# A change to a kernel

A Trainium2 kernel in raw Bass. Each change is traced through the code before it is run; then its result is given, and at the end why.

## The inputs

From the reference program:

~~~python
kernel_name = 'mk_adaln_ffn_d1_seqx_r2_4e4282'
~~~

The reference program's inputs, by name, type and shape:

~~~text
x: float32 [8, 512, 512]
cond_256: float32 [8, 128]
L0_cond_q_right: float32 [4, 128]
L0_cond_spectral_gate: float32 [1, 1, 1, 128]
L0_ffn_gate_w: float32 [8, 512]
L0_ffn_w1: float32 [8, 512, 512]
L0_ffn_w2: float32 [8, 512, 512]
~~~

## The kernel

This version passes the check below. Parts that the changes do not touch are left out, as marked.

~~~python
import numpy as np
from contextlib import ExitStack
import concourse.bass as bass
from concourse import mybir
FP32 = mybir.dt.float32
F32R = mybir.dt.float32r
FP16 = mybir.dt.float16
U32 = mybir.dt.uint32
I32 = mybir.dt.int32
ALU = mybir.AluOpType
ACT = mybir.ActivationFunctionType
AX = mybir.AxisListType
P = 128
B, T_SEQ, D = 8, 512, 512
N = B * T_SEQ
NT = N // P
E, F = 8, 512
CAP = N // E
C4 = D // P
F4 = F // P
S4 = CAP // P
TG = 512
NG = N // TG
TPG = TG // P
CHUNKS = ((0, 12), (12, 24), (24, 28), (28, 32))
GW = 32
XRING = 4
KV, KA = 4, 3
KT = KV + KA
ROUNDS = 8
TC = P // E
KEY_MID = 0.5
NA, NB = 32, 16
SPARE = CAP
NEPS = 1e-8
THRESHOLD = 0.9
KEY_ULP = 2.0 ** -24
FILLED = -6144.0
EMPTY = 8192.0
CF, NCF = {}, 0
for _name, _width in (("ident", P), ("sel", E), ("join", E), ("ranks", E), ("signA", 16), ("signB", 16), ("octet", NA), ("spare", S4), ("start", KT), ("need", KT),
                      ("step", ROUNDS * KT), ("offset", ROUNDS * KT)):
    CF[_name] = (NCF, NCF + _width)
    NCF += _width
CH, NCH = {}, 0
for _name, _width in (("tok", NT), ("iota", NA * NT), ("spread", P), ("ones", P), ("chunks", P), ("lower", P)):
    CH[_name] = (NCH, NCH + _width)
    NCH += _width
QA, QB, QG = 13, 29, 45
NQ = QG + E * C4
SA = [[1, -1, -1, -1], [1, 1, -1, 1], [1, 1, 1, -1], [1, -1, 1, 1]]
SB = [[1, 1, 1, 1], [-1, 1, -1, 1], [-1, 1, 1, -1], [-1, -1, 1, 1]]
def build(nc, xt_d, x_d, small_d, w1_d, w2_d, cf_d, ch_d, out_d):
    probs_d = nc.dram_tensor("probs_scratch", (N * E, 1), FP32, kind="Internal").ap()
    ctx = ExitStack()
    with ctx:
        ctx.enter_context(nc.allow_low_precision(reason="counts up to 256 are exact in float16"))
        def sb(name, shape, dt=FP32):
            return ctx.enter_context(nc.sbuf_tensor(name, shape, dt))
        def sem(name):
            return ctx.enter_context(nc.semaphore(name))
        cf = sb("cf", [P, NCF])
        ch = sb("ch", [P, NCH], FP16)
        small = sb("small", [P, NQ])
        cfv = lambda k: cf[:, CF[k][0]:CF[k][1]]
# ... lines 66 to 73 left out
        gfold = sb("gfold", [P, C4, GW])
        region = sb("region", [P, XRING * C4 * TG])
        xt = region[:, :].rearrange("p (r c n) -> p r c n", r=XRING, c=C4)
# ... lines 77 to 107 left out
        gath = sb("gath", [P, E, S4], U32)
# ... lines 109 to 114 left out
        w2h = [sb(f"w2h{i}", [P, F4, D], F32R) for i in range(2)]
        w2l = [sb(f"w2l{i}", [P, F4, D], F32R) for i in range(2)]
        xg = sb("xg", [P, S4, D])
        xh = sb("xh", [P, C4, CAP], F32R)
        xl = sb("xl", [P, C4, CAP], F32R)
        hf = sb("hf", [P, 2, CAP])
        hh = sb("hh", [P, F4, CAP], F32R)
        hl = sb("hl", [P, F4, CAP], F32R)
        score = sb("score", [P, 2, S4])
        ysb = sb("ysb", [P, S4, D])
        before = xg[:, 0:2, :].rearrange("p s d -> p (s d)").rearrange("p (t e f) -> p t e f", e=E, f=E)
        mass = xg[:, 2:4, :].rearrange("p s d -> p (s d)").rearrange("p (t e f) -> p t e f", e=E, f=E)
        parts = hf
        diag = ysb[:, :, :].rearrange("p s d -> p (s d)").rearrange("p (q c) -> p q c", c=P)
        bank = [ctx.enter_context(nc.psum_tensor(f"bank{i}", [P, 512], FP32)) for i in range(8)]
        xbank, hbank, ybank = bank[0:2], bank[2:4], bank[4:6]
        ubank, vbank = bank[6], bank[7]
        pbank, lbank, rbank = bank[1:3], [bank[i] for i in (0, 3, 5, 6)], bank[4]
        fbank, kbank, cbank, obank = lbank, bank[7], bank[1:3], bank[5]
        small_in, cf_in, ch_in = sem("small_in"), sem("cf_in"), sem("ch_in")
        xt_in = [sem(f"xt_in{i}") for i in range(XRING)]
        w1_in = [sem(f"w1_in{i}") for i in range(2)]
        w2_in = sem("w2_in")
        out_base, probs_out = sem("out_base"), sem("probs_out")
        squares, roots = sem("squares"), sem("roots")
        rot_ready, diag_ready, fold_mm = sem("rot_ready"), sem("diag_ready"), sem("fold_mm")
        gate_folded, parts_mm, parts_ev, logits_mm = sem("gate_folded"), sem("parts_mm"), sem("parts_ev"), sem("logits_mm")
        dve_step = sem("dve_step")
        centred, exped, prob_ready = sem("centred"), sem("exped"), sem("prob_ready")
        lev_ready, lev_mm = sem("lev_ready"), sem("lev_mm")
        key_ready, key_mm = sem("key_ready"), sem("key_mm")
        thr_ready, cnt_v, cnt_a, cnt_mm = sem("thr_ready"), sem("cnt_v"), sem("cnt_a"), sem("cnt_mm")
        base_ready, tb_mm = sem("base_ready"), sem("tb_mm")
        incl_ready, off_mm = sem("incl_ready"), sem("off_mm")
        hot_ready, u_mm, u_ev, v_mm, slots_ready = (sem(n) for n in ("hot_ready", "u_mm", "u_ev", "v_mm", "slots_ready"))
        xg_in = sem("xg_in")
        score_in = [sem(f"score_in{i}") for i in range(2)]
        xt_mm, x_hi, x_lo = sem("xt_mm"), sem("x_hi"), sem("x_lo")
        w1_rot, w1_hi, w1_lo = sem("w1_rot"), sem("w1_hi"), sem("w1_lo")
        w2_hi, w2_lo = sem("w2_hi"), sem("w2_lo")
        h_mm, h_act, h_hi, h_lo = sem("h_mm"), sem("h_act"), sem("h_hi"), sem("h_lo")
        y_mm, y_ev = sem("y_mm"), sem("y_ev")
# ... lines 157 to 159 left out
        def _(sp):
            sp.dma_start(small[:, :], small_d).then_inc(small_in, 16)
            def load_x(g):
                if g >= XRING:
                    sp.wait_ge(parts_mm, g - XRING + 1)
                sp.dma_start(xt[:, g % XRING], xt_d[g]).then_inc(xt_in[g % XRING], 16)
            def load_w1(e):
                if e >= 2:
                    sp.wait_ge(w1_rot, C4 * (e - 1))
                sp.dma_start(w1raw[:, e % 2], w1_d[e]).then_inc(w1_in[e % 2], 16)
            def load_w2(e):
                if e >= 1:
                    sp.wait_ge(w2_lo, e)
                sp.dma_start(w2raw[:, :, :], w2_d[e]).then_inc(w2_in, 16)
            sp.dma_start(cf[:, :], cf_d).then_inc(cf_in, 16)
            for g in range(NG // 2):
                load_x(g)
            sp.dma_start(ch[:, :], ch_d).then_inc(ch_in, 16)
            for g in range(NG // 2, NG):
                load_x(g)
            load_w1(0)
            load_w1(1)
            load_w2(0)
            sp.dma_start(out_d[0:N, :], x_d).then_inc(out_base, 16)
            sp.dma_start(out_d[N:N + SPARE, :], x_d[0:SPARE, :]).then_inc(out_base, 16)
            sp.wait_ge(prob_ready, len(CHUNKS))
            sp.dma_start(probs_d.rearrange("(p n) o -> p (n o)", p=P),
                         prob[:, :, :].rearrange("p t e -> p (t e)")).then_inc(probs_out, 16)
            for e in range(1, E):
                load_w2(e)
                if e + 1 < E:
                    load_w1(e + 1)
            for s in range(S4):
                sp.wait_ge(added[s], 16 * E)
        @block.gpsimd
        def _(pool):
            def gather(e):
                pool.wait_ge(slots_ready, e + 1)
                if e >= 1:
                    pool.wait_ge(xt_mm, C4 * e)
                for s in range(S4):
                    pool.indirect_dma_start(xg[:, s, :], None, x_d,
                                            bass.IndirectOffsetOnAxis(gath[:, e, s:s + 1], 0)).then_inc(xg_in, 16)
                for s in range(S4):
                    pool.indirect_dma_start(score[:, e % 2, s:s + 1], None, probs_d,
                                            bass.IndirectOffsetOnAxis(pidx[:, e, s:s + 1], 0)).then_inc(score_in[e % 2], 16)
            def scatter(e):
                for s in range(S4):
                    if e >= 1:
                        pool.wait_ge(added[s], 16 * e)
                for s in range(S4):
                    pool.wait_ge(y_ev, S4 * e + s + 1)
                    pool.indirect_dma_start(out_d, bass.IndirectOffsetOnAxis(scat[:, e, s:s + 1], 0),
                                            ysb[:, s, :], None, compute_op=ALU.add).then_inc(added[s], 16)
            pool.wait_ge(probs_out, 16)
            gather(0)
            for e in range(E):
                if e + 1 < E:
                    gather(e + 1)
                if e == 0:
                    pool.wait_ge(out_base, 32)
                scatter(e)
        @block.scalar
        def _(act):
            act.wait_ge(squares, 1)
            nc.scalar.activation(nrm[:, 4:6], nrm[:, 2:4], ACT.Sqrt).then_inc(roots, 1)
            def w1_high(e, j):
                act.wait_ge(w1_rot, C4 * e + j + 1)
                if e >= 2:
                    act.wait_ge(h_mm, F4 * (e - 1))
                nc.scalar.activation(w1h[e % 2][:, j, :], w1rot[:, j, :], ACT.Copy).then_inc(w1_hi, 1)
            def w2_high(e):
                act.wait_ge(w2_in, 16 * (e + 1))
                if e >= 2:
                    act.wait_ge(y_mm, S4 * (e - 1))
                nc.scalar.activation(w2h[e % 2][:, :, :], w2raw[:, :, :], ACT.Copy).then_inc(w2_hi, 1)
            def x_high(e):
                for j in range(C4):
                    act.wait_ge(xt_mm, C4 * e + j + 1)
                    nc.scalar.activation(xh[:, j, :], xbank[j % 2][:, :], ACT.Copy).then_inc(x_hi, 1)
            def hidden(e, f):
                n = F4 * e + f
                act.wait_ge(h_mm, n + 1)
                if n >= 2:
                    act.wait_ge(h_lo, n - 1)
                nc.scalar.activation(hf[:, n % 2, :], hbank[n % 2][:, :], ACT.Gelu).then_inc(h_act, 1)
                act.wait_ge(h_act, n + 1)
                if e >= 1:
                    act.wait_ge(y_mm, S4 * e)
                nc.scalar.activation(hh[:, f, :], hf[:, n % 2, :], ACT.Copy).then_inc(h_hi, 1)
            def y_out(e, s):
                n = S4 * e + s
                act.wait_ge(y_mm, n + 1)
                if s == 0:
                    act.wait_ge(score_in[e % 2], 16 * S4 * (e // 2 + 1))
                if e >= 1:
                    act.wait_ge(added[s], 16 * e)
                nc.scalar.activation(ysb[:, s, :], ybank[n % 2][:, :], ACT.Copy,
                                     scale=score[:, e % 2, s:s + 1]).then_inc(y_ev, 1)
            act.wait_ge(rot_ready, 1)
            for q in range(16):
                last = nc.scalar.activation(diag[:, q, :], cfv("ident"), ACT.Copy,
                                            scale=rot[:, q // 4, q % 4:q % 4 + 1])
            last.then_inc(diag_ready, 1)
            def part_out(g):
                act.wait_ge(parts_mm, g + 1)
                if g >= 2:
                    act.wait_ge(logits_mm, g - 1)
                nc.scalar.activation(parts[:, g % 2, :], pbank[g % 2][:, :], ACT.Copy).then_inc(parts_ev, 1)
            def exp(c):
                lo, hi = CHUNKS[c]
                act.wait_ge(centred, c + 1)
                nc.scalar.activation(cent[:, lo:hi], cent[:, lo:hi], ACT.Exp).then_inc(exped, 1)
            def w1_folded(j):
                act.wait_ge(fold_mm, j + 1)
                nc.scalar.activation(w1rot[:, j, :], fbank[j][:, :], ACT.Copy).then_inc(w1_rot, 1)
            g = 0
            for c, (_, hi) in enumerate(CHUNKS):
# ... lines 278 to 285 left out
            for r in range(ROUNDS):
                act.wait_ge(thr_ready, r + 1)
                if r >= 2:
                    act.wait_ge(cnt_mm, r - 1)
                for k in range(KV, KT):
                    last = nc.scalar.activation(hits[:, k, :], keys[:, :], ACT.Sign, bias=thr[:, r % 2, k:k + 1],
                                                accum_out=cnt[:, r % 2, k:k + 1])
                last.then_inc(cnt_a, 1)
                if r == ROUNDS // 2:
                    w1_folded(2)
                    w1_high(0, 2)
            w1_folded(3)
            w1_high(0, 3)
            w2_high(0)
            x_high(0)
            for e in range(E):
                for f in range(F4):
                    hidden(e, f)
                if e + 1 < E:
                    for j in range(C4 - 1):
                        w1_high(e + 1, j)
                    x_high(e + 1)
                    w1_high(e + 1, C4 - 1)
                y_out(e, 0)
                if e + 1 < E:
                    w2_high(e + 1)
                for s in range(1, S4):
                    y_out(e, s)
        @block.vector
        def _(dve):
            steps = [0]
            def then(ins):
                steps[0] += 1
                ins.then_inc(dve_step, 1)
                dve.wait_ge(dve_step, steps[0])
            def rotate_w1(e, j):
                if j == 0:
                    dve.wait_ge(w1_in[e % 2], 16 * (e // 2 + 1))
                    if e >= 1:
                        dve.wait_ge(w1_lo, e)
                dst = w1rot[:, j, :]
                then(nc.vector.tensor_scalar(dst, w1raw[:, e % 2, 0, :], rot[:, j, 0:1], None, ALU.mult))
                for i in range(1, C4):
                    ins = nc.vector.scalar_tensor_tensor(dst, w1raw[:, e % 2, i, :], rot[:, j, i:i + 1], dst,
                                                         ALU.mult, ALU.add)
                    if i < C4 - 1:
                        then(ins)
                ins.then_inc(w1_rot, 1)
            def w1_low(e):
                dve.wait_ge(w1_hi, C4 * (e + 1))
                nc.vector.tensor_tensor(w1l[e % 2][:, :, :], w1rot[:, :, :], w1h[e % 2][:, :, :].bitcast(FP32),
                                        ALU.subtract).then_inc(w1_lo, 1)
            def w2_low(e):
                dve.wait_ge(w2_hi, e + 1)
                nc.vector.tensor_tensor(w2l[e % 2][:, :, :], w2raw[:, :, :], w2h[e % 2][:, :, :].bitcast(FP32),
                                        ALU.subtract).then_inc(w2_lo, 1)
            def x_low(e):
                for j in range(C4):
                    dve.wait_ge(x_hi, C4 * e + j + 1)
                    nc.vector.tensor_tensor(xl[:, j, :], xbank[j % 2][:, :], xh[:, j, :].bitcast(FP32),
                                            ALU.subtract).then_inc(x_lo, 1)
            def h_low(e, f):
                n = F4 * e + f
                dve.wait_ge(h_hi, n + 1)
                nc.vector.tensor_tensor(hl[:, f, :], hf[:, n % 2, :], hh[:, f, :].bitcast(FP32),
                                        ALU.subtract).then_inc(h_lo, 1)
            def one_hots(e):
                if e >= 1:
                    dve.wait_ge(u_mm, e)
                iota = chv("iota").rearrange("p (a t) -> p a t", t=NT)
                nc.vector.tensor_tensor(hotA[:, :, :], ab[:, e, 0, :].unsqueeze(1).to_broadcast([P, NA, NT]),
                                        iota, ALU.is_equal)
                then(nc.vector.tensor_tensor(hotB[:, NB:, :], ab[:, e, 1, :].unsqueeze(1).to_broadcast([P, NB, NT]),
                                             iota[:, 0:NB, :], ALU.is_equal))
                nc.vector.tensor_tensor(hotB[:, 0:NB, :], hotB[:, NB:, :],
                                        chv("tok").unsqueeze(1).to_broadcast([P, NB, NT]), ALU.mult).then_inc(hot_ready, 1)
            def table_rows(e):
                dve.wait_ge(u_mm, e + 1)
                nc.vector.tensor_copy(tabU[:, :], ubank[0:2 * NB, 0:NA]).then_inc(u_ev, 1)
            def slot_tables(e):
                dve.wait_ge(v_mm, e + 1)
                then(nc.vector.tensor_tensor(tabV[:, :], vbank[:, 0:NA], cfv("octet"), ALU.mult))
                then(nc.vector.tensor_reduce(tabf[:, :], tabV[:, :].rearrange("p (g c) -> p c g", c=S4), AX.X, ALU.add))
                nc.vector.scalar_tensor_tensor(scat[:, e, :], tabf[:, :], EMPTY, cfv("spare"), ALU.add, ALU.min)
                then(nc.vector.tensor_scalar(tabV[:, 0:S4], tabf[:, :], EMPTY, float(N - 1), ALU.add, ALU.min))
                nc.vector.tensor_scalar(pidx[:, e, :], tabV[:, 0:S4], float(E), float(e), ALU.mult, ALU.add)
                nc.vector.tensor_copy(gath[:, e, :], tabV[:, 0:S4]).then_inc(slots_ready, 1)
            def places(e0, e1):
                w = e1 - e0
                flat = lambda x: x[:, e0:e1].rearrange("p e m t -> p (e m t)")
                for m, op in enumerate((ALU.is_gt, ALU.is_equal)):
                    ins = nc.vector.tensor_tensor(mask[:, e0:e1, m, :].rearrange("p e t -> p t e"), key[:, :, e0:e1],
                                                  tb[:, e0:e1].unsqueeze(1).to_broadcast([P, NT, w]), op)
                then(ins)
                nc.vector.tensor_tensor_scan(flat(incl), seg[:, 0:w * 2 * NT], flat(mask), 0.0, ALU.mult,
                                             ALU.add).then_inc(incl_ready, 1)
                dve.wait_ge(off_mm, 1 if e0 == 0 else 2)
                low = obank[:, 0:2 * w].rearrange("p (e m) -> p e m", m=2)
                tot = obank[:, 2 * w:4 * w].rearrange("p (e m) -> p e m", m=2)
                then(nc.vector.tensor_scalar(off[:, e0:e1, :], low, 1.0 + 2 * N, None, ALU.subtract))
                then(nc.vector.tensor_tensor(off[:, e0:e1, 1:2], off[:, e0:e1, 1:2], tot[:, :, 0:1], ALU.add))
                then(nc.vector.tensor_tensor(pos[:, e0:e1], incl[:, e0:e1],
                                             off[:, e0:e1, :].unsqueeze(3).to_broadcast([P, w, 2, NT]), ALU.add))
                then(nc.vector.tensor_tensor(flat(pos), flat(pos), flat(mask), ALU.mult))
                then(nc.vector.scalar_tensor_tensor(posi[:, e0:e1], pos[:, e0:e1, 0, :], 2.0 * N, pos[:, e0:e1, 1, :],
                                                    ALU.add, ALU.add))
                nc.vector.tensor_scalar(pab[:, e0:e1, 0, :], posi[:, e0:e1], 4, None, ALU.logical_shift_right)
                then(nc.vector.tensor_scalar(pab[:, e0:e1, 1, :], posi[:, e0:e1], NB - 1, None, ALU.bitwise_and))
                then(nc.vector.tensor_copy(flat(ab), flat(pab)))
# ... lines 395 to 398 left out
            then(nc.vector.tensor_reduce(nrm[:, 1:2], sq[:, 8:12], AX.X, ALU.add))
            nc.vector.tensor_scalar(nrm[:, 2:4], nrm[:, 0:2], NEPS, None, ALU.add).then_inc(squares, 1)
            dve.wait_ge(cf_in, 16)
            nc.vector.tensor_tensor(facA[:, :, :].rearrange("p i k -> p (i k)"), small[:, QA:QB], cfv("signA"), ALU.mult)
            then(nc.vector.tensor_tensor(facB[:, :, :].rearrange("p j k -> p (j k)"), small[:, QB:QG], cfv("signB"), ALU.mult))
            then(nc.vector.tensor_tensor(ham[:, :, :, :], facA[:, :, :].unsqueeze(1).to_broadcast([P, 4, 4, 4]),
                                         facB[:, :, :].unsqueeze(2).to_broadcast([P, 4, 4, 4]), ALU.mult))
            nc.vector.tensor_reduce(rot[:, :, :], ham[:, :, :, :], AX.X, ALU.add)
            dve.wait_ge(roots, 1)
            then(nc.vector.reciprocal(nrm[:, 6:8], nrm[:, 4:6]))
            then(nc.vector.tensor_tensor(nrm[:, 6:8], nrm[:, 6:8], nrm[:, 2:4], ALU.mult))
# ... lines 410 to 412 left out
            then(nc.vector.tensor_scalar(nrm[:, 10:11], nrm[:, 9:10], small[:, 12:13], 4.0, ALU.mult, ALU.mult))
            nc.vector.tensor_scalar(rot[:, :, :], rot[:, :, :], nrm[:, 10:11], None, ALU.mult).then_inc(rot_ready, 1)
            dve.wait_ge(rot_ready, 1)
            gw = small[:, QG:NQ].rearrange("p (e c) -> p e c", c=C4)
            then(nc.vector.tensor_tensor(gprod[:, :, :, :], rot[:, :, :].unsqueeze(2).to_broadcast([P, C4, E, C4]),
                                         gw.unsqueeze(1).to_broadcast([P, C4, E, C4]), ALU.mult))
            nc.vector.tensor_reduce(gfold[:, :, 0:E], gprod[:, :, :, :], AX.X, ALU.add).then_inc(gate_folded, 1)
            nc.vector.memset(seg[:, :], 1.0)
            then(nc.vector.memset(before, 0.0))
            nc.vector.memset(seg[:, :].rearrange("p (g t) -> p g t", t=NT)[:, :, 0:1], 0.0)
            def route(c):
                lo, hi = CHUNKS[c]
                w = hi - lo
                sl = slice(lo, hi)
                logits = lbank[c][:, 0:w * E].rearrange("p (t e) -> p t e", e=E)
                bef, mas = before[:, 0:w], mass[:, 0:w]
                wide = lambda a: a.unsqueeze(2).to_broadcast([P, w, E])
                dve.wait_ge(logits_mm, hi // TPG)
                then(nc.vector.tensor_reduce(rmax[:, sl], logits, AX.X, ALU.max))
                nc.vector.tensor_tensor(cent[:, sl], logits, wide(rmax[:, sl]), ALU.subtract).then_inc(centred, 1)
                dve.wait_ge(exped, c + 1)
                then(nc.vector.tensor_reduce(rsum[:, sl], cent[:, sl], AX.X, ALU.add))
                then(nc.vector.reciprocal(rsum[:, sl], rsum[:, sl]))
                nc.vector.tensor_tensor(prob[:, sl], cent[:, sl], wide(rsum[:, sl]), ALU.mult).then_inc(prob_ready, 1)
                dve.wait_ge(prob_ready, c + 1)
                for e in range(E):
                    for f0, f1, op in ((0, e, ALU.is_ge), (e + 1, E, ALU.is_gt)):
# ... lines 440 to 472 left out
            for r in range(ROUNDS):
# ... lines 474 to 476 left out
                if r >= 2:
                    dve.wait_ge(cnt_mm, r - 1)
                for k in range(KV):
                    last = nc.vector.tensor_scalar(hits[:, k, :], keys[:, :], thr[:, now, k:k + 1], None, ALU.is_ge, ALU.add,
                                                   accum_out=cnt[:, now, k:k + 1])
                last.then_inc(cnt_v, 1)
                dve.wait_ge(cnt_mm, r + 1)
                then(nc.vector.scalar_tensor_tensor(passed[:, :], cbank[now][:, 0:KT], 0.0, cfv("need"), ALU.add,
                                                    ALU.is_ge, accum_out=best[:, :]))
# ... lines 486 to 492 left out
            ins.then_inc(base_ready, 1)
            dve.wait_ge(tb_mm, 1)
            then(nc.vector.tensor_copy(tb[:, :], kbank[:, 0:E]))
            places(0, 1)
            one_hots(0)
            table_rows(0)
            slot_tables(0)
            w1_low(0)
            places(1, E)
            x_low(0)
            one_hots(1)
            for e in range(E):
                more = e + 1 < E
                w2_low(e)
                if 1 <= e < E - 2:
                    one_hots(e + 2)
                for f in range(F4):
                    if more and f >= 1:
                        rotate_w1(e + 1, f - 1)
                    h_low(e, f)
                    if e == 0 and f == 0:
                        table_rows(1)
                    if e == 0 and f == 1:
                        slot_tables(1)
                if e == 0:
                    one_hots(2)
                if more:
                    x_low(e + 1)
                if e + 2 < E:
                    table_rows(e + 2)
                if more:
                    rotate_w1(e + 1, C4 - 1)
                    w1_low(e + 1)
                if e + 2 < E:
                    slot_tables(e + 2)
        @block.tensor
        def _(pe):
            ident = cfv("ident")
            def slot_rows(e):
                pe.wait_ge(hot_ready, e + 1)
                if e >= 1:
                    pe.wait_ge(u_ev, e)
                for t in range(NT):
                    last = nc.tensor.matmul(ubank[0:2 * NB, 0:NA], hotB[:, :, t], hotA[:, :, t],
                                            start=(t == 0), stop=(t == NT - 1))
                last.then_inc(u_mm, 1)
            def slot_spread(e):
                pe.wait_ge(u_ev, e + 1)
                if e >= 1:
                    pe.wait_ge(slots_ready, e)
                nc.tensor.matmul(vbank[:, 0:NA], chv("spread")[0:2 * NB, :], tabU[:, :],
                                 start=True, stop=True).then_inc(v_mm, 1)
            def transpose_x(e):
                pe.wait_ge(xg_in, 16 * S4 * (e + 1))
                for j in range(C4):
                    n = C4 * e + j
                    if n >= 2:
                        pe.wait_ge(x_lo, n - 1)
                    for s in range(S4):
                        last = nc.tensor.transpose(xbank[j % 2][:, s * P:(s + 1) * P], xg[:, s, j * P:(j + 1) * P], ident)
                    last.then_inc(xt_mm, 1)
            def split_product(dst, ah, al, bh, bl, first, last):
                nc.tensor.matmul(dst, ah, bh, start=first, stop=False)
                nc.tensor.matmul(dst, ah, bl, start=False, stop=False)
                return nc.tensor.matmul(dst, al, bh, start=False, stop=last)
            def layer1(e, f):
                if f == 0:
                    pe.wait_ge(w1_lo, e + 1)
                n = F4 * e + f
                if n >= 2:
                    pe.wait_ge(h_act, n - 1)
                fs = slice(f * P, (f + 1) * P)
                for j in range(C4):
                    if f == 0:
                        pe.wait_ge(x_lo, C4 * e + j + 1)
                    last = split_product(hbank[n % 2][:, :], w1h[e % 2][:, j, fs], w1l[e % 2][:, j, fs],
                                         xh[:, j, :], xl[:, j, :], j == 0, j == C4 - 1)
                last.then_inc(h_mm, 1)
            def layer2(e, blocks):
                pe.wait_ge(w2_lo, e + 1)
                pe.wait_ge(h_lo, F4 * (e + 1))
                for s in blocks:
                    n = S4 * e + s
                    if n >= 2:
                        pe.wait_ge(y_ev, n - 1)
                    ss = slice(s * P, (s + 1) * P)
                    for f in range(F4):
                        last = split_product(ybank[n % 2][:, :], hh[:, f, ss], hl[:, f, ss],
                                             w2h[e % 2][:, f, :], w2l[e % 2][:, f, :], f == 0, f == F4 - 1)
                    last.then_inc(y_mm, 1)
            def gate_parts(g):
                pe.wait_ge(xt_in[g % XRING], 16 * (g // XRING + 1))
                if g >= 2:
                    pe.wait_ge(parts_ev, g - 1)
                for j in range(C4):
                    last = nc.tensor.matmul(pbank[g % 2][j * GW:(j + 1) * GW, :], gfold[:, j, :], xt[:, g % XRING, j, :],
                                            start=True, stop=True)
                last.then_inc(parts_mm, 1)
            def join_parts(g):
                pe.wait_ge(parts_ev, g + 1)
                c = next(c for c, (lo, hi) in enumerate(CHUNKS) if lo <= g * TPG < hi)
                for u in range(TPG):
                    t = g * TPG + u - CHUNKS[c][0]
                    last = nc.tensor.matmul(lbank[c][:, t * E:(t + 1) * E], parts[:, g % 2, u * P:(u + 1) * P], cfv("join"),
                                            start=True, stop=True)
                last.then_inc(logits_mm, 1)
            def count_ranks(c):
                pe.wait_ge(lev_ready, c + 1)
                for t in range(*CHUNKS[c]):
                    last = nc.tensor.matmul(rbank[:, 0:E * E], chv("ones"), lev[:, t].rearrange("p r e -> p (r e)"),
                                            start=(t == 0), stop=(t == NT - 1))
                if c == len(CHUNKS) - 1:
                    last.then_inc(lev_mm, 1)
            def fold(j, i):
                term = nc.tensor.matmul(fbank[j][:, :], diag[:, j * C4 + i, :], w1raw[:, 0, i, :],
                                        start=(i == 0), stop=(i == C4 - 1))
                if i == C4 - 1:
                    term.then_inc(fold_mm, 1)
            pe.wait_ge(gate_folded, 1)
            for g in range(NG):
                gate_parts(g)
                if g == 0:
                    pe.wait_ge(cf_in, 16)
                else:
                    join_parts(g - 1)
                if g == 5:
                    pe.wait_ge(ch_in, 16)
                    count_ranks(0)
            join_parts(NG - 1)
            count_ranks(1)
            pe.wait_ge(diag_ready, 1)
            pe.wait_ge(w1_in[0], 16)
            pe.wait_ge(centred, len(CHUNKS))
            for i in range(C4):
                fold(0, i)
            count_ranks(2)
            for i in range(C4):
                fold(1, i)
            count_ranks(3)
            pe.wait_ge(cf_in, 16)
            pe.wait_ge(key_ready, 1)
            for c in range(NT // TC):
                last = nc.tensor.transpose(kbank[:, c * P:(c + 1) * P],
                                           key[:, c * TC:(c + 1) * TC, :].rearrange("p t e -> p (t e)"), ident)
            last.then_inc(key_mm, 1)
            for r in range(ROUNDS):
                fold(2 + r // C4, r % C4)
                pe.wait_ge(cnt_v, r + 1)
                pe.wait_ge(cnt_a, r + 1)
                nc.tensor.matmul(cbank[r % 2][:, 0:KT], chv("chunks"), cnt[:, r % 2, :],
                                 start=True, stop=True).then_inc(cnt_mm, 1)
            pe.wait_ge(base_ready, 1)
            nc.tensor.matmul(kbank[:, 0:E], base[:, ROUNDS % 2, 0:1].to_broadcast([P, P]), cfv("sel"),
                             start=True, stop=True).then_inc(tb_mm, 1)
            def count_before(n, e0, e1):
                pe.wait_ge(incl_ready, n + 1)
                ends = incl[:, e0:e1, :, NT - 1].rearrange("p e m -> p (e m)")
                w = 2 * (e1 - e0)
                nc.tensor.matmul(obank[:, 0:w], chv("lower"), ends, start=True, stop=True)
                nc.tensor.matmul(obank[:, w:2 * w], chv("ones"), ends, start=True, stop=True).then_inc(off_mm, 1)
            pe.wait_ge(w1_rot, C4)
            count_before(0, 0, 1)
            slot_rows(0)
            slot_spread(0)
            count_before(1, 1, E)
            transpose_x(0)
            for e in range(E):
                layer1(e, 0)
                if e == 0:
                    slot_rows(1)
                layer1(e, 1)
                if e == 0:
                    slot_spread(1)
                layer1(e, 2)
                layer1(e, 3)
                if e + 1 < E:
                    transpose_x(e + 1)
                if e + 2 < E:
                    slot_rows(e + 2)
                layer2(e, range(S4 // 2))
                if e + 2 < E:
                    slot_spread(e + 2)
                layer2(e, range(S4 // 2, S4))
def shape_constants():
    p = np.arange(P)
    cf = np.zeros((P, NCF), np.float32)
    ch = np.zeros((P, NCH), np.float16)
    cf[:, slice(*CF["ident"])] = np.eye(P)
    cf[:, slice(*CF["sel"])] = p[:, None] == np.arange(E)[None]
    cf[:, slice(*CF["join"])] = p[:, None] % GW == np.arange(E)[None]
    cf[:, slice(*CF["ranks"])] = np.arange(1, E + 1)[None]
    cf[:, slice(*CF["signA"])] = np.ravel(SA)[None]
    cf[:, slice(*CF["signB"])] = np.ravel(np.transpose(SB))[None]
    k = np.arange(KT)
    act = k >= KV
    sign = np.where(act, -1.0, 1.0)
    cf[:, slice(*CF["start"])] = -KEY_MID * sign
    cf[:, slice(*CF["need"])] = np.where(act, 2.0 * CAP - N, CAP)
    for r in range(ROUNDS):
        step = float(KT + 1) ** -(r + 1)
        cf[:, CF["step"][0] + r * KT:CF["step"][0] + (r + 1) * KT] = sign * step
        cf[:, CF["offset"][0] + r * KT:CF["offset"][0] + (r + 1) * KT] = sign * ((k + 1) * step - act * KEY_ULP / 2)
    cf[:, slice(*CF["octet"])] = np.arange(NA)[None] // S4 == p[:, None] % (P // NB)
    cf[:, slice(*CF["spare"])] = N + p[:, None] * S4 + np.arange(S4)[None]
    ch[:, slice(*CH["tok"])] = np.arange(NT)[None] + p[:, None] * NT - N // 2
    ch[:, slice(*CH["iota"])] = np.repeat(np.arange(NA), NT)[None]
    b_of_p = p // (P // NB)
    spread = np.zeros((P, P))
    for b in range(NB):
        spread[b] = b_of_p == b
        spread[NB + b] = (b_of_p == b) * FILLED
    ch[:, slice(*CH["spread"])] = spread
    ch[:, slice(*CH["ones"])] = 1
    ch[:, slice(*CH["chunks"])] = p[:, None] % E == p[None] % E
    ch[:, slice(*CH["lower"])] = p[:, None] < p[None]
    return cf, ch
def kernel(x, cond_256, L0_cond_q_right, L0_cond_spectral_gate, L0_ffn_gate_w, L0_ffn_w1, L0_ffn_w2):
# ... lines 710 to 712 left out
    xt = np.ascontiguousarray(rows.reshape(P, NG, TPG, C4, P).transpose(1, 4, 3, 2, 0)).reshape(NG, P, C4, TG)
# ... lines 714 to 720 left out
    cf, ch = shape_constants()
    nc = bacc.Bacc("TRN2", target_bir_lowering=False, num_devices=1)
    arrays, aps = {}, []
    for name, a in (("xt", xt), ("x", rows), ("small", small), ("w1", w1), ("w2", w2), ("cf", cf), ("ch", ch)):
        arrays[f"in_{name}"] = a
        aps.append(nc.dram_tensor(f"in_{name}", a.shape, mybir.dt.from_np(a.dtype), kind="ExternalInput").ap())
    out = nc.dram_tensor("out", (N + SPARE, D), FP32, kind="ExternalOutput").ap()
# ... lines 728 to 731 left out
~~~

## The check

Each version is built for the chip and then run in the instruction-level simulator with its race detector on. The run must end, and the outputs must be finite and agree with the reference within bounds. A version can fail by a data race, a semaphore race, a deadlock, NaN or inf, wrong values, a read of memory that it has not written, or a refusal by the build. The simulator fills memory that was never written with NaN and refuses most reads of bytes that still belong to an earlier tile. The race detector takes semaphore waits and drains, with what follows from them, as order. Queue order serves between TensorE's matmuls and transposes, except in the row-tile case below; on another engine it does not order a compute instruction's write after an earlier compute instruction's read, whatever the distance. It also counts as data races, when nothing orders them, two engines on one PSUM bank and 32-partition quadrant, reads included; two matmuls from different row tiles of one tiling mode into one bank and quadrant; and two Pool instructions in which different Q7 cores both read or both write the same 16 partitions, the cores being counted from each operand's start partition. A wait on an engine's compute instruction covers its earlier compute instructions. Most reads of SBUF or PSUM bytes last written under another tensor's name are refused, padding included.

## Change 1, to the kernel above

~~~diff
--- before.py
+++ after.py
@@ -22,7 +22,7 @@
 TG = 512
 NG = N // TG
 TPG = TG // P
-CHUNKS = ((0, 12), (12, 24), (24, 28), (28, 32))
+CHUNKS = ((0, 12), (12, 24), (24, 32))
 GW = 32
 XRING = 4
 KV, KA = 4, 3
@@ -38,7 +38,7 @@
 FILLED = -6144.0
 EMPTY = 8192.0
 CF, NCF = {}, 0
-for _name, _width in (("ident", P), ("sel", E), ("join", E), ("ranks", E), ("signA", 16), ("signB", 16), ("octet", NA), ("spare", S4), ("start", KT), ("need", KT),
+for _name, _width in (("ident", P), ("sel", E), ("ranks", E), ("signA", 16), ("signB", 16), ("octet", NA), ("spare", S4), ("start", KT), ("need", KT),
                       ("step", ROUNDS * KT), ("offset", ROUNDS * KT)):
     CF[_name] = (NCF, NCF + _width)
     NCF += _width
@@ -122,15 +122,17 @@
         hl = sb("hl", [P, F4, CAP], F32R)
         score = sb("score", [P, 2, S4])
         ysb = sb("ysb", [P, S4, D])
+        warm = sb("warm", [P, 1])
         before = xg[:, 0:2, :].rearrange("p s d -> p (s d)").rearrange("p (t e f) -> p t e f", e=E, f=E)
         mass = xg[:, 2:4, :].rearrange("p s d -> p (s d)").rearrange("p (t e f) -> p t e f", e=E, f=E)
-        parts = hf
+        parts = hf[:, :, 0:P]
         diag = ysb[:, :, :].rearrange("p s d -> p (s d)").rearrange("p (q c) -> p q c", c=P)
         bank = [ctx.enter_context(nc.psum_tensor(f"bank{i}", [P, 512], FP32)) for i in range(8)]
         xbank, hbank, ybank = bank[0:2], bank[2:4], bank[4:6]
         ubank, vbank = bank[6], bank[7]
-        pbank, lbank, rbank = bank[1:3], [bank[i] for i in (0, 3, 5, 6)], bank[4]
-        fbank, kbank, cbank, obank = lbank, bank[7], bank[1:3], bank[5]
+        xb = lambda e, j: bank[j] if e == 0 else xbank[j % 2]
+        pbank, lbank, rbank = bank[1:3], [bank[i] for i in (0, 3, 5)], bank[4]
+        fbank, kbank, cbank, obank = [bank[i] for i in (6, 0, 3, 5)], bank[7], bank[1:3], bank[5]
         small_in, cf_in, ch_in = sem("small_in"), sem("cf_in"), sem("ch_in")
         xt_in = [sem(f"xt_in{i}") for i in range(XRING)]
         w1_in = [sem(f"w1_in{i}") for i in range(2)]
@@ -147,7 +149,7 @@
         base_ready, tb_mm = sem("base_ready"), sem("tb_mm")
         incl_ready, off_mm = sem("incl_ready"), sem("off_mm")
         hot_ready, u_mm, u_ev, v_mm, slots_ready = (sem(n) for n in ("hot_ready", "u_mm", "u_ev", "v_mm", "slots_ready"))
-        xg_in = sem("xg_in")
+        xg_in = [sem(f"xg_in{i}") for i in range(S4)]
         score_in = [sem(f"score_in{i}") for i in range(2)]
         xt_mm, x_hi, x_lo = sem("xt_mm"), sem("x_hi"), sem("x_lo")
         w1_rot, w1_hi, w1_lo = sem("w1_rot"), sem("w1_hi"), sem("w1_lo")
@@ -199,7 +201,7 @@
                     pool.wait_ge(xt_mm, C4 * e)
                 for s in range(S4):
                     pool.indirect_dma_start(xg[:, s, :], None, x_d,
-                                            bass.IndirectOffsetOnAxis(gath[:, e, s:s + 1], 0)).then_inc(xg_in, 16)
+                                            bass.IndirectOffsetOnAxis(gath[:, e, s:s + 1], 0)).then_inc(xg_in[s], 16)
                 for s in range(S4):
                     pool.indirect_dma_start(score[:, e % 2, s:s + 1], None, probs_d,
                                             bass.IndirectOffsetOnAxis(pidx[:, e, s:s + 1], 0)).then_inc(score_in[e % 2], 16)
@@ -233,10 +235,9 @@
                 if e >= 2:
                     act.wait_ge(y_mm, S4 * (e - 1))
                 nc.scalar.activation(w2h[e % 2][:, :, :], w2raw[:, :, :], ACT.Copy).then_inc(w2_hi, 1)
-            def x_high(e):
-                for j in range(C4):
-                    act.wait_ge(xt_mm, C4 * e + j + 1)
-                    nc.scalar.activation(xh[:, j, :], xbank[j % 2][:, :], ACT.Copy).then_inc(x_hi, 1)
+            def x_high(e, j):
+                act.wait_ge(xt_mm, C4 * e + j + 1)
+                nc.scalar.activation(xh[:, j, :], xb(e, j)[:, :], ACT.Copy).then_inc(x_hi, 1)
             def hidden(e, f):
                 n = F4 * e + f
                 act.wait_ge(h_mm, n + 1)
@@ -265,7 +266,7 @@
                 act.wait_ge(parts_mm, g + 1)
                 if g >= 2:
                     act.wait_ge(logits_mm, g - 1)
-                nc.scalar.activation(parts[:, g % 2, :], pbank[g % 2][:, :], ACT.Copy).then_inc(parts_ev, 1)
+                nc.scalar.activation(parts[:, g % 2, :], pbank[g % 2][:, 0:P], ACT.Copy).then_inc(parts_ev, 1)
             def exp(c):
                 lo, hi = CHUNKS[c]
                 act.wait_ge(centred, c + 1)
@@ -291,26 +292,39 @@
                     last = nc.scalar.activation(hits[:, k, :], keys[:, :], ACT.Sign, bias=thr[:, r % 2, k:k + 1],
                                                 accum_out=cnt[:, r % 2, k:k + 1])
                 last.then_inc(cnt_a, 1)
-                if r == ROUNDS // 2:
+                if r == ROUNDS // 2 + 1:
                     w1_folded(2)
                     w1_high(0, 2)
             w1_folded(3)
             w1_high(0, 3)
             w2_high(0)
-            x_high(0)
+            nc.scalar.activation(warm[:, :], cfv("ident")[:, 0:1], ACT.Gelu)
+            for j in range(C4):
+                x_high(0, j)
             for e in range(E):
-                for f in range(F4):
-                    hidden(e, f)
-                if e + 1 < E:
-                    for j in range(C4 - 1):
-                        w1_high(e + 1, j)
-                    x_high(e + 1)
-                    w1_high(e + 1, C4 - 1)
+                more = e + 1 < E
+                hidden(e, 0)
+                hidden(e, 1)
+                if more:
+                    w1_high(e + 1, 0)
+                hidden(e, 2)
+                if more:
+                    w1_high(e + 1, 1)
+                hidden(e, 3)
+                if more:
+                    x_high(e + 1, 0)
+                    x_high(e + 1, 1)
+                    w1_high(e + 1, 2)
                 y_out(e, 0)
-                if e + 1 < E:
+                if more:
+                    x_high(e + 1, 2)
+                    x_high(e + 1, 3)
+                    w1_high(e + 1, 3)
+                y_out(e, 1)
+                if more:
                     w2_high(e + 1)
-                for s in range(1, S4):
-                    y_out(e, s)
+                y_out(e, 2)
+                y_out(e, 3)
         @block.vector
         def _(dve):
             steps = [0]
@@ -339,11 +353,10 @@
                 dve.wait_ge(w2_hi, e + 1)
                 nc.vector.tensor_tensor(w2l[e % 2][:, :, :], w2raw[:, :, :], w2h[e % 2][:, :, :].bitcast(FP32),
                                         ALU.subtract).then_inc(w2_lo, 1)
-            def x_low(e):
-                for j in range(C4):
-                    dve.wait_ge(x_hi, C4 * e + j + 1)
-                    nc.vector.tensor_tensor(xl[:, j, :], xbank[j % 2][:, :], xh[:, j, :].bitcast(FP32),
-                                            ALU.subtract).then_inc(x_lo, 1)
+            def x_low(e, j):
+                dve.wait_ge(x_hi, C4 * e + j + 1)
+                nc.vector.tensor_tensor(xl[:, j, :], xb(e, j)[:, :], xh[:, j, :].bitcast(FP32),
+                                        ALU.subtract).then_inc(x_lo, 1)
             def h_low(e, f):
                 n = F4 * e + f
                 dve.wait_ge(h_hi, n + 1)
@@ -424,7 +437,7 @@
                 lo, hi = CHUNKS[c]
                 w = hi - lo
                 sl = slice(lo, hi)
-                logits = lbank[c][:, 0:w * E].rearrange("p (t e) -> p t e", e=E)
+                logits = lbank[c][:, 0:w * GW].rearrange("p (t x) -> p t x", x=GW)[:, :, 0:E]
                 bef, mas = before[:, 0:w], mass[:, 0:w]
                 wide = lambda a: a.unsqueeze(2).to_broadcast([P, w, E])
                 dve.wait_ge(logits_mm, hi // TPG)
@@ -499,29 +512,40 @@
             slot_tables(0)
             w1_low(0)
             places(1, E)
-            x_low(0)
             one_hots(1)
+            for j in range(C4):
+                x_low(0, j)
             for e in range(E):
                 more = e + 1 < E
                 w2_low(e)
                 if 1 <= e < E - 2:
                     one_hots(e + 2)
-                for f in range(F4):
-                    if more and f >= 1:
-                        rotate_w1(e + 1, f - 1)
-                    h_low(e, f)
-                    if e == 0 and f == 0:
-                        table_rows(1)
-                    if e == 0 and f == 1:
-                        slot_tables(1)
+                if e and more:
+                    rotate_w1(e + 1, 0)
+                h_low(e, 0)
+                if e == 0:
+                    table_rows(1)
+                    rotate_w1(1, 0)
+                if more:
+                    rotate_w1(e + 1, 1)
+                h_low(e, 1)
+                if e == 0:
+                    slot_tables(1)
+                if more:
+                    rotate_w1(e + 1, 2)
+                h_low(e, 2)
+                h_low(e, 3)
                 if e == 0:
                     one_hots(2)
                 if more:
-                    x_low(e + 1)
+                    x_low(e + 1, 0)
+                    x_low(e + 1, 1)
                 if e + 2 < E:
                     table_rows(e + 2)
                 if more:
-                    rotate_w1(e + 1, C4 - 1)
+                    rotate_w1(e + 1, 3)
+                    x_low(e + 1, 2)
+                    x_low(e + 1, 3)
                     w1_low(e + 1)
                 if e + 2 < E:
                     slot_tables(e + 2)
@@ -542,15 +566,24 @@
                     pe.wait_ge(slots_ready, e)
                 nc.tensor.matmul(vbank[:, 0:NA], chv("spread")[0:2 * NB, :], tabU[:, :],
                                  start=True, stop=True).then_inc(v_mm, 1)
-            def transpose_x(e):
-                pe.wait_ge(xg_in, 16 * S4 * (e + 1))
-                for j in range(C4):
-                    n = C4 * e + j
-                    if n >= 2:
-                        pe.wait_ge(x_lo, n - 1)
+            def transpose_x(e, chunks):
+                for s in range(S4):
+                    pe.wait_ge(xg_in[s], 16 * (e + 1))
+                for j in chunks:
+                    if e >= 1 and C4 * e + j >= C4 + 2:
+                        pe.wait_ge(x_lo, C4 * e + j - 1)
+                    elif e == 1:
+                        pe.wait_ge(x_lo, C4)
                     for s in range(S4):
                         last = nc.tensor.transpose(xbank[j % 2][:, s * P:(s + 1) * P], xg[:, s, j * P:(j + 1) * P], ident)
                     last.then_inc(xt_mm, 1)
+            def transpose_x0():
+                for s in range(S4):
+                    pe.wait_ge(xg_in[s], 16)
+                    for j in range(C4):
+                        last = nc.tensor.transpose(xb(0, j)[:, s * P:(s + 1) * P], xg[:, s, j * P:(j + 1) * P], ident)
+                        if s == S4 - 1:
+                            last.then_inc(xt_mm, 1)
             def split_product(dst, ah, al, bh, bl, first, last):
                 nc.tensor.matmul(dst, ah, bh, start=first, stop=False)
                 nc.tensor.matmul(dst, ah, bl, start=False, stop=False)
@@ -568,34 +601,32 @@
                     last = split_product(hbank[n % 2][:, :], w1h[e % 2][:, j, fs], w1l[e % 2][:, j, fs],
                                          xh[:, j, :], xl[:, j, :], j == 0, j == C4 - 1)
                 last.then_inc(h_mm, 1)
-            def layer2(e, blocks):
-                pe.wait_ge(w2_lo, e + 1)
-                pe.wait_ge(h_lo, F4 * (e + 1))
-                for s in blocks:
-                    n = S4 * e + s
-                    if n >= 2:
-                        pe.wait_ge(y_ev, n - 1)
-                    ss = slice(s * P, (s + 1) * P)
-                    for f in range(F4):
-                        last = split_product(ybank[n % 2][:, :], hh[:, f, ss], hl[:, f, ss],
-                                             w2h[e % 2][:, f, :], w2l[e % 2][:, f, :], f == 0, f == F4 - 1)
-                    last.then_inc(y_mm, 1)
-            def gate_parts(g):
+            def layer2(e, s):
+                if s == 0:
+                    pe.wait_ge(w2_lo, e + 1)
+                    pe.wait_ge(h_lo, F4 * (e + 1))
+                n = S4 * e + s
+                if n >= 2:
+                    pe.wait_ge(y_ev, n - 1)
+                ss = slice(s * P, (s + 1) * P)
+                for f in range(F4):
+                    last = split_product(ybank[n % 2][:, :], hh[:, f, ss], hl[:, f, ss],
+                                         w2h[e % 2][:, f, :], w2l[e % 2][:, f, :], f == 0, f == F4 - 1)
+                last.then_inc(y_mm, 1)
+            def gate(g):
                 pe.wait_ge(xt_in[g % XRING], 16 * (g // XRING + 1))
                 if g >= 2:
                     pe.wait_ge(parts_ev, g - 1)
                 for j in range(C4):
-                    last = nc.tensor.matmul(pbank[g % 2][j * GW:(j + 1) * GW, :], gfold[:, j, :], xt[:, g % XRING, j, :],
-                                            start=True, stop=True)
+                    for u in range(TPG):
+                        last = nc.tensor.matmul(pbank[g % 2][u * GW:(u + 1) * GW, 0:P], gfold[:, j, :],
+                                                xt[:, g % XRING, j, u * P:(u + 1) * P], start=(j == 0), stop=(j == C4 - 1))
                 last.then_inc(parts_mm, 1)
-            def join_parts(g):
+            def logits_by_token(g):
                 pe.wait_ge(parts_ev, g + 1)
                 c = next(c for c, (lo, hi) in enumerate(CHUNKS) if lo <= g * TPG < hi)
-                for u in range(TPG):
-                    t = g * TPG + u - CHUNKS[c][0]
-                    last = nc.tensor.matmul(lbank[c][:, t * E:(t + 1) * E], parts[:, g % 2, u * P:(u + 1) * P], cfv("join"),
-                                            start=True, stop=True)
-                last.then_inc(logits_mm, 1)
+                at = g * TPG * GW - CHUNKS[c][0] * GW
+                nc.tensor.transpose(lbank[c][:, at:at + P], parts[:, g % 2, :], ident).then_inc(logits_mm, 1)
             def count_ranks(c):
                 pe.wait_ge(lev_ready, c + 1)
                 for t in range(*CHUNKS[c]):
@@ -610,25 +641,23 @@
                     term.then_inc(fold_mm, 1)
             pe.wait_ge(gate_folded, 1)
             for g in range(NG):
-                gate_parts(g)
+                gate(g)
                 if g == 0:
                     pe.wait_ge(cf_in, 16)
                 else:
-                    join_parts(g - 1)
-                if g == 5:
-                    pe.wait_ge(ch_in, 16)
-                    count_ranks(0)
-            join_parts(NG - 1)
-            count_ranks(1)
+                    logits_by_token(g - 1)
+            logits_by_token(NG - 1)
+            pe.wait_ge(ch_in, 16)
+            count_ranks(0)
             pe.wait_ge(diag_ready, 1)
             pe.wait_ge(w1_in[0], 16)
-            pe.wait_ge(centred, len(CHUNKS))
             for i in range(C4):
                 fold(0, i)
-            count_ranks(2)
+            count_ranks(1)
             for i in range(C4):
                 fold(1, i)
-            count_ranks(3)
+            count_ranks(2)
+            pe.wait_ge(centred, len(CHUNKS))
             pe.wait_ge(cf_in, 16)
             pe.wait_ge(key_ready, 1)
             for c in range(NT // TC):
@@ -655,7 +684,7 @@
             slot_rows(0)
             slot_spread(0)
             count_before(1, 1, E)
-            transpose_x(0)
+            transpose_x0()
             for e in range(E):
                 layer1(e, 0)
                 if e == 0:
@@ -666,20 +695,23 @@
                 layer1(e, 2)
                 layer1(e, 3)
                 if e + 1 < E:
-                    transpose_x(e + 1)
+                    transpose_x(e + 1, (0, 1))
                 if e + 2 < E:
                     slot_rows(e + 2)
-                layer2(e, range(S4 // 2))
+                layer2(e, 0)
+                if e + 1 < E:
+                    transpose_x(e + 1, (2, 3))
+                layer2(e, 1)
                 if e + 2 < E:
                     slot_spread(e + 2)
-                layer2(e, range(S4 // 2, S4))
+                layer2(e, 2)
+                layer2(e, 3)
 def shape_constants():
     p = np.arange(P)
     cf = np.zeros((P, NCF), np.float32)
     ch = np.zeros((P, NCH), np.float16)
     cf[:, slice(*CF["ident"])] = np.eye(P)
     cf[:, slice(*CF["sel"])] = p[:, None] == np.arange(E)[None]
-    cf[:, slice(*CF["join"])] = p[:, None] % GW == np.arange(E)[None]
     cf[:, slice(*CF["ranks"])] = np.arange(1, E + 1)[None]
     cf[:, slice(*CF["signA"])] = np.ravel(SA)[None]
     cf[:, slice(*CF["signB"])] = np.ravel(np.transpose(SB))[None]
~~~

### Trace

1. Hunks in order:
 - `CHUNKS` goes from four entries to three, the last being (24, 32). The `join` constant goes.
 - `warm` is new (4 bytes per partition). `parts` narrows to `hf[:, :, 0:P]`. `xb(e, j)` is new: `bank[j]` for e == 0. `lbank` is banks 0, 3, 5; `fbank` is banks 6, 0, 3, 5.
 - `xg_in` becomes one semaphore per s, also in `gather`.
 - `x_high` and `x_low` take one j and read `xb(e, j)`.
 - `part_out` copies 0:P. The fold-2 evacuation moves to round 5. A Gelu on `warm` is added, and the ACT expert loop is interleaved.
 - `route` reads logits at pitch `GW`. The DVE expert loop is reordered.
 - `transpose_x` takes chunks; `transpose_x0` is new; `layer2` takes one s; `gate` and `logits_by_token` replace the parts and join pair.
 - The `count_ranks` and `centred` waits move. The PE expert loop is interleaved.

2. Gate matmuls. Output is `pbank[g % 2][u * GW:(u + 1) * GW, 0:P]`, starting at partitions 0, 32, 64, 96, with `start=(j == 0)`. Do four interleaved groups in one bank clear each other? The Trainium skill's PSUM page puts the zero region at bank × written quadrant, and each u has its own quadrant. All use the full 128 rows, so no different row tiles meet. Each group accumulates over j = 0..3 correctly.

3. Logits. The transpose of `parts[:, g % 2, :]` puts expert e of token block u at column 32u + e. For g = 0, 1, 2, `at` is 0, 128, 256 (end 384); g = 3 starts again at 0 in bank 3; g = 6, 7 give 0 and 128 in bank 5. The 12-wide chunk reads 12·32 = 384 columns, first E of each 32. Indices agree. `parts` slots are guarded by `logits_mm` g - 1, pbank slots by `parts_ev` g - 1. Parts of `route` and the ACT chunk loop (lines 278 to 285) are left out; nothing is concluded from them.

4. Fold banks. The removed early `centred` wait protected logits banks. fold(0) goes to bank 6, which holds no logits. fold(1) goes to bank 0 after `count_ranks(1)`, hence after `lev_ready` 2. Its increment is in left-out lines, though it is a chunk-1 product and chunk 0 was routed before. fold(2) in bank 3 and fold(3) in bank 5 come after `pe.wait_ge(centred, len(CHUNKS))`, so value 3. Evacuation of fold(2) at r = 5: PE issues its last term at r = 3 before needing `cnt_a` 4, so ACT does not block the rounds.

5. Bank 5 is also `obank`, bank 6 `ubank`, and banks 0 and 3 are transposed into. `pe.wait_ge(w1_rot, C4)` comes first and means all four folds were copied out. Banks 1 and 2 were `cbank`; `base_ready`, awaited earlier by PE, follows DVE's last count read. So the writes of `transpose_x0` into banks 0 to 3 are ordered after the older readers.

6. `transpose_x0` waits `xg_in[s]` 16 for each s, writes 128 columns of each bank j, and at s = 3 raises `xt_mm` to 1, 2, 3, 4. `x_high(0, j)` waits j + 1, `x_low(0, j)` waits `x_hi` j + 1. Readers start after the data. The remaining question is who next writes banks 0 to 3.

7. Banks 0 and 1: `transpose_x(1, (0, 1))`. At j = 0, `C4 * e + j` = 4 is below 6, so the branch `elif e == 1` waits `x_lo` 4. j = 1 likewise. j = 2 waits 5 and j = 3 waits 6. For e = 2, j = 0 the wait is 7. Each covers the last reader of that bank.

8. Banks 2 and 3 are also `hbank = bank[2:4]`. Does `layer1(0, 0)` wait for the readers of bank 2? Its lines are unchanged: `pe.wait_ge(w1_lo, e + 1)` gives 1; n = 0, so the `h_act` wait is skipped; at j = 0 there is `pe.wait_ge(x_lo, C4 * e + j + 1)`, so value 1; then `split_product(hbank[0][:, :], ...)` writes bank 2 with start set, all 128 partitions.

9. At `x_lo` = 1 only `x_low(0, 0)` is known complete, which implies `x_hi` ≥ 1. Chunk 2 of x is in bank 2 and is read by ACT in `x_high(0, 2)` (needs `xt_mm` 3) and by DVE in `x_low(0, 2)` (needs `x_hi` 3). `w1_low(0)` is ahead of the x_low calls on DVE, so `w1_lo` 1 proves nothing about them. `w1_hi` 4, which it awaits, is raised before `x_high` on ACT.

10. Could another chain order them? PE's waits between `transpose_x0` and that first matmul are only `w1_lo` 1 and `x_lo` 1. The matching `x_lo` 3, which would cover both reads, is awaited at j = 2, after six matmuls into bank 2. So the write is unordered with the ACT read and with the DVE read of the same bank and all quadrants. In fact `x_low(0, 2)` cannot have happened when `x_lo` is just 1, and matmuls follow at once. The PSUM page calls such a pair a collision. The old version used banks 0 and 1 for x, so this overlap did not exist.

11. Bank 3, `layer1(0, 1)`: by then PE has waited `x_lo` 4 at j = 3 of f = 0, so `xb(0, 3)` is finished. That one holds.

12. The rest, briefly. ACT `w1_high(1, 0)` needs `w1_rot` 5; DVE rotates after `h_low(0, 0)` and `table_rows(1)`, whose `u_mm` 2 follows `layer1(0, 0)` on PE. `y_out(0, 0)` precedes `x_high(1, 2)`; PE puts `layer2(0, 0)` before `transpose_x(1, (2, 3))`, whose `x_lo` 5 and 6 come from chunks ACT has already copied. No cycle appears. `warm` is only written, and its `ident` input follows `rot_ready`, after `cf_in`. Each `xg_in[s]` has one DMA in flight, since the next gather waits `xt_mm` 4e.

13. Weighing: builds appear legal, and the printed paths up to the first expert are ordered. The first fault is the first product of expert 0 overwriting bank 2 while the x chunk there is still to be read by ACT and DVE. It would also spoil values, but the race detector meets the unordered accesses first. The forecast is a data race on bank 2.

Verdict before the run: it fails with a data race (chance of passing: 4 in 100).

### Result

The version failed with a data race.

~~~text
PsumBankConflict: PSUM bank conflict (core 0): PE WRITE(bank2) and the earlier Activation READ(bank2) both use PSUM bank 2, partitions 0-31, and nothing orders them: the earlier instruction is Activation instruction #65 and engine PE is only synchronized with Activation instructions through #63.
Prior Instruction I-582 : ACT Activation wait:S[xt_mm]>=3 out=[dt.float32r@xh_set+1024:[[2048, 128], [1, 512]]] in=[dt.float32@bank2_set:[[512, 128], [1, 512]], 0, 1, 0] func=ActivationFunctionType.Copy  update:S[x_hi]++1
Current Instruction I-2157 :  PE Matmult wait:S[x_lo]>=1 out=[dt.float32@bank2_set:[[512, 128], [1, 512]]] in=[dt.float32r@xh_set:[[2048, 128], [1, 512]], dt.float32r@w1h0_set:[[2048, 128], [1, 128]]] start_tensor_calc=True stop_tensor_calc=False tile_size=(128, 128) tile_position=(0, 0) 
~~~

## Trying a fix

Steps 8 to 10 found this fault. I-582 is `x_high(0, 2)`, Activation #65, waiting `xt_mm` 3; I-2157 opens `layer1(0, 0)` at `x_lo` 1 and covers Activation only through #63. Expert 0's first product needs `x_lo` 4 before writing bank 2.

~~~diff
--- before.py
+++ after.py
@@ -598,5 +598,5 @@
                 for j in range(C4):
                     if f == 0:
-                        pe.wait_ge(x_lo, C4 * e + j + 1)
+                        pe.wait_ge(x_lo, C4 if e == 0 else C4 * e + j + 1)
                     last = split_product(hbank[n % 2][:, :], w1h[e % 2][:, j, fs], w1l[e % 2][:, j, fs],
                                          xh[:, j, :], xl[:, j, :], j == 0, j == C4 - 1)
~~~

`x_lo` 4 follows all four `x_low(0, j)` reads, and each of those follows its `x_high(0, j)`, so banks 2 and 3 are free before expert 0's products. No cycle arises: `transpose_x0` has issued every transpose, and neither ACT nor DVE needs a layer product before chunk 3 is split. No semaphore or memory is added. The risk left is a later fault in the interleaved expert loop; its printed waits appear consistent. Chance of passing: 88 in 100.

The patched version passed the check.

The run confirms that waiting for all four splits orders bank 2, though the patched version was not run on a chip. The patch cures the fault but orders more than needed. The cause says the first product "needs `x_lo` 4"; 3 covers bank 2's readers, and the old wait at j = 3 already protects bank 3. Expert 0's first products no longer overlap the splitting of chunks 1 to 3. Mending `xb` instead, with chunk 2 outside `hbank`, could keep that overlap.

## Why change 1 failed

A wait for `x_lo` covers the ACT and DVE reads only of the chunks it counts, so `x_lo` 1 frees bank 0 and says nothing of chunk 2 in bank 2. PE may write a shared bank only after the last ACT and DVE read of the chunk held there. Before the change, x used only banks 0 and 1, apart from `hbank`.

The Trainium skill's PSUM page says that two engines on one bank and quadrant at the same time raise `PSUM_COLLISION`, and that colliding reads mostly return wrong data. Even where the accesses do not coincide, the early matmul can overwrite x data that is still to be read, so the results on a chip could be wrong.

The trace in hindsight. The trace's forecast of a data race on bank 2 was right, and steps 8 to 10 decided it. Step 11 also holds: the wait at j = 3 protects bank 3. The message names only the ACT read; the code leaves the DVE read of the same chunk unordered too. Step 4's remark on what raises `lev_ready`, and step 3's on `route`, touch left-out lines. The patched version keeps the fold, gate and logits code and passes, which settles those doubts for the simulator. The trace named no second fault, and none showed.

To carry over. When a change spreads staged data over more PSUM banks, find the next writer of each added bank and check that the semaphore count it waits for covers the last reader of that bank, not just the first chunk's.
